# GpSimd per-tile Newton chains for the layernorm reciprocal square roots and the inverse norm: their internal synchronisation

A Trainium2 kernel in raw Bass, reviewed for correctness before it was run.

## The reference

~~~python
import numpy as np
import jax
import jax.numpy as jnp
def _softmax(x, axis=-1):
    return jax.nn.softmax(x, axis=axis)
def _gelu(x):
    return jax.nn.gelu(x, approximate=True)
def _silu(x):
    return jax.nn.silu(x)
def _sigmoid(x):
    return jax.nn.sigmoid(x)
def _layernorm(x, axis=-1, eps=1e-05):
    m = jnp.mean(x, axis=axis, keepdims=True)
    v = jnp.var(x, axis=axis, keepdims=True)
    return (x - m) / jnp.sqrt(v + eps)
def _scatter_add(tgt, idx, src, axis=0):
    return tgt.at[idx].add(src)
def _segment_sum(src, seg, n):
    return jax.ops.segment_sum(src, seg, n)
kernel_name = 'mk_perceiver_d1_seqx_r4_4e488f'
def setup_inputs(seed: int=0):
    np.random.seed(seed)
    _w = jnp.asarray
    def _rec_inputs():
        import jax
        import jax.numpy as jnp
        _rk = jax.random.key(seed)
        x = 7.22e-05 + 1 * jax.random.normal(jax.random.fold_in(_rk, 1), (64, 32, 256), jnp.float32)
        _lenS = 32 - jax.random.randint(jax.random.fold_in(_rk, 7), (64,), 0, max(1, 32 // 4) + 1, jnp.int32)
        _lenS2 = 257 - jax.random.randint(jax.random.fold_in(_rk, 8), (64,), 0, max(1, 257 // 4) + 1, jnp.int32)
        _ctx_768P = jax.random.normal(jax.random.fold_in(_rk, 11), (64, 16, 192), jnp.float32)
        _ctx_768c = jax.random.dirichlet(jax.random.fold_in(_rk, 511), 0.3 * jnp.ones((16,), jnp.float32), (64, 257))
        _ctx_768t = jnp.einsum('bsk,bkd->bsd', _ctx_768c, _ctx_768P)
        _ctx_768t = _ctx_768t * jax.lax.rsqrt(jnp.mean(jnp.square(_ctx_768t)) + 1e-12) * 0.953939
        ctx_768 = 3.88148e-05 + 0.999967 * (_ctx_768t + 0.3 * jax.random.normal(jax.random.fold_in(_rk, 611), (64, 257, 192), jnp.float32))
        _validS = jnp.arange(32)[None, :] < _lenS[:, None]
        _validS2 = jnp.arange(257)[None, :] < _lenS2[:, None]
        _causal = jnp.tril(jnp.ones((32, 32), dtype=bool))
        mask_BxS_bf1 = jnp.ones((64, 32), dtype=bool)
        mask_BxS2_bf1 = jnp.ones((64, 257), dtype=bool)
        return (x, ctx_768, mask_BxS_bf1, mask_BxS2_bf1)
    x, ctx_768, mask_BxS_bf1, mask_BxS2_bf1 = _rec_inputs()
    def _L0_xattn_setup():
        import jax, jax.numpy as jnp
        import numpy as np
        B, T, DT, G, DV = (16, 128, 256, 144, 192)
        H, DH = (4, 32)
        INNER = H * DH
        HID = 4 * DT
        N_STATE = 64
        K_TOP = 32
        def layernorm(x, g, b, eps=1e-05):
            m = x.mean(-1, keepdims=True)
            v = x.var(-1, keepdims=True)
            return (x - m) * jax.lax.rsqrt(v + eps) * g + b
        def s4d(x, log_dt, A_re, A_im, C_re, C_im, D_skip):
            Bb, L, D = x.shape
            dt = jnp.exp(log_dt)
            A = A_re + 1j * A_im
            C = C_re + 1j * C_im
            dtA = dt[:, None] * A
            dC = C * (jnp.exp(dtA) - 1.0) / A
            powers = jnp.exp(dtA[:, :, None] * jnp.arange(L))
            K = 2.0 * jnp.einsum('dn,dnl->dl', dC, powers).real
            n = 2 * L
            Kf = jnp.fft.rfft(K, n=n, axis=-1)
            xf = jnp.fft.rfft(x, n=n, axis=1)
            y = jnp.fft.irfft(xf * Kf.T[None], n=n, axis=1)[:, :L]
            return y + x * D_skip
        key = jax.random.key(seed)
        ks = jax.random.split(key, 16)
        s = 0.02
        inp = {'x_text': jax.random.normal(ks[0], (B, T, DT), jnp.float32), 'x_vision': jax.random.normal(ks[1], (B, G, DV), jnp.float32), 'text_mask': jnp.ones((B, T), bool), 'vision_mask': jnp.ones((B, G), bool), 'Wq': jax.random.normal(ks[2], (DT, INNER), jnp.float32) * s, 'Wk': jax.random.normal(ks[3], (DV, INNER), jnp.float32) * s, 'Wv': jax.random.normal(ks[4], (DV, DT), jnp.float32) * s, 'W_film_in': jax.random.normal(ks[5], (DT, 2 * DT), jnp.float32) * s, 'b_film_in': jnp.zeros((2 * DT,), jnp.float32), 'W_film_out': jax.random.normal(ks[6], (DT, 2 * DT), jnp.float32) * s, 'b_film_out': jnp.zeros((2 * DT,), jnp.float32), 'g_norm_in': jnp.ones((DT,), jnp.float32), 'b_norm_in': jnp.zeros((DT,), jnp.float32), 'g_norm_out': jnp.ones((DT,), jnp.float32), 'b_norm_out': jnp.zeros((DT,), jnp.float32), 'g_ffn': jnp.ones((DT,), jnp.float32), 'b_ffn': jnp.zeros((DT,), jnp.float32), 'W1': jax.random.normal(ks[7], (DT, HID), jnp.float32) * s, 'b1': jnp.zeros((HID,), jnp.float32), 'W2': jax.random.normal(ks[8], (HID, DT), jnp.float32) * s, 'b2': jnp.zeros((DT,), jnp.float32), 'log_dt': jnp.log(0.001) + jax.random.uniform(ks[9], (DT,), jnp.float32) * (jnp.log(0.1) - jnp.log(0.001)), 'A_re': -0.5 * jnp.ones((DT, N_STATE), jnp.float32), 'A_im': jnp.tile(jnp.pi * jnp.arange(N_STATE, dtype=jnp.float32), (DT, 1)), 'C_re': jax.random.normal(ks[10], (DT, N_STATE), jnp.float32) * 0.5 ** 0.5, 'C_im': jax.random.normal(ks[11], (DT, N_STATE), jnp.float32) * 0.5 ** 0.5, 'D_skip': jax.random.normal(ks[12], (DT,), jnp.float32), 'mod_gate': jnp.array(0.5, jnp.float32)}
        return inp
    _L0_xattn_all = _L0_xattn_setup()
    _L0_xattn_in = {k: v for k, v in _L0_xattn_all.items() if k in ('Wq', 'Wk', 'Wv', 'W_film_in', 'b_film_in', 'W_film_out', 'b_film_out', 'g_norm_in', 'b_norm_in', 'g_norm_out', 'b_norm_out', 'g_ffn', 'b_ffn', 'W1', 'b1', 'W2', 'b2', 'log_dt', 'A_re', 'A_im', 'C_re', 'C_im', 'D_skip', 'mod_gate')}
    del _L0_xattn_all
    def _L0_attn_setup():
        import jax, jax.numpy as jnp
        import numpy as np
        D_MODEL = 256
        HEADS = 16
        SCALE = float(np.sqrt(D_MODEL / HEADS))
        key = jax.random.key(seed)
        ks = jax.random.split(key, 5)
        B, S, D = (4, 512, D_MODEL)
        q = jax.random.normal(ks[0], (B, S, D), dtype=jnp.float32)
        init = 0.02
        wq = jax.random.normal(ks[1], (D, D), dtype=jnp.float32) * init
        wk = jax.random.normal(ks[2], (D, D), dtype=jnp.float32) * init
        wv = jax.random.normal(ks[3], (D, D), dtype=jnp.float32) * init
        wo = jax.random.normal(ks[4], (D, D), dtype=jnp.float32) * init
        return {'q': q, 'wq': wq, 'wk': wk, 'wv': wv, 'wo': wo}
    _L0_attn_all = _L0_attn_setup()
    _L0_attn_in = {k: v for k, v in _L0_attn_all.items() if k in ('wq', 'wk', 'wv', 'wo')}
    del _L0_attn_all
    def _L0_ffn_setup():
        import jax, jax.numpy as jnp
        import numpy as np
        D_MODEL = 256
        D_FF = 1024
        N_EXPERTS = 8
        D_EXPERT = D_FF // N_EXPERTS
        TOP_K = 2
        LB_WEIGHT = 0.01
        B, S = (4, 512)
        def _top_k_softmax(logits, k):
            vals, _ = jax.lax.top_k(logits, k)
            thresh = vals[..., -1:]
            masked = jnp.where(logits >= thresh, logits, -jnp.inf)
            return jax.nn.softmax(masked, axis=-1)
        key = jax.random.key(seed)
        ks = jax.random.split(key, 8)
        x = jax.random.normal(ks[0], (B, S, D_MODEL), dtype=jnp.float32)
        w1 = jax.random.normal(ks[1], (N_EXPERTS, D_MODEL, D_EXPERT), dtype=jnp.float32) * (1.0 / np.sqrt(D_MODEL))
        b1 = jnp.zeros((N_EXPERTS, D_EXPERT), dtype=jnp.float32)
        w2 = jax.random.normal(ks[2], (N_EXPERTS, D_EXPERT, D_MODEL), dtype=jnp.float32) * (1.0 / np.sqrt(D_EXPERT))
        b2 = jnp.zeros((N_EXPERTS, D_MODEL), dtype=jnp.float32)
        centroids = jax.random.normal(ks[3], (N_EXPERTS, D_MODEL), dtype=jnp.float32) * 0.02
        w_route = jax.random.normal(ks[4], (N_EXPERTS, D_MODEL), dtype=jnp.float32) * (1.0 / np.sqrt(D_MODEL))
        return {'x': x, 'w1': w1, 'b1': b1, 'w2': w2, 'b2': b2, 'centroids': centroids, 'w_route': w_route}
    _L0_ffn_all = _L0_ffn_setup()
    _L0_ffn_in = {k: v for k, v in _L0_ffn_all.items() if k in ('w1', 'b1', 'w2', 'b2', 'centroids', 'w_route')}
    del _L0_ffn_all
    return {'x': x, 'ctx_768': ctx_768, 'mask_BxS_bf1': mask_BxS_bf1, 'mask_BxS2_bf1': mask_BxS2_bf1, 'L0_xattn_Wq': _L0_xattn_in['Wq'], 'L0_xattn_Wk': _L0_xattn_in['Wk'], 'L0_xattn_Wv': _L0_xattn_in['Wv'], 'L0_xattn_W_film_in': _L0_xattn_in['W_film_in'], 'L0_xattn_b_film_in': _L0_xattn_in['b_film_in'], 'L0_xattn_W_film_out': _L0_xattn_in['W_film_out'], 'L0_xattn_b_film_out': _L0_xattn_in['b_film_out'], 'L0_xattn_g_norm_in': _L0_xattn_in['g_norm_in'], 'L0_xattn_b_norm_in': _L0_xattn_in['b_norm_in'], 'L0_xattn_g_norm_out': _L0_xattn_in['g_norm_out'], 'L0_xattn_b_norm_out': _L0_xattn_in['b_norm_out'], 'L0_xattn_g_ffn': _L0_xattn_in['g_ffn'], 'L0_xattn_b_ffn': _L0_xattn_in['b_ffn'], 'L0_xattn_W1': _L0_xattn_in['W1'], 'L0_xattn_b1': _L0_xattn_in['b1'], 'L0_xattn_W2': _L0_xattn_in['W2'], 'L0_xattn_b2': _L0_xattn_in['b2'], 'L0_xattn_log_dt': _L0_xattn_in['log_dt'], 'L0_xattn_A_re': _L0_xattn_in['A_re'], 'L0_xattn_A_im': _L0_xattn_in['A_im'], 'L0_xattn_C_re': _L0_xattn_in['C_re'], 'L0_xattn_C_im': _L0_xattn_in['C_im'], 'L0_xattn_D_skip': _L0_xattn_in['D_skip'], 'L0_xattn_mod_gate': _L0_xattn_in['mod_gate'], 'L0_attn_wq': _L0_attn_in['wq'], 'L0_attn_wk': _L0_attn_in['wk'], 'L0_attn_wv': _L0_attn_in['wv'], 'L0_attn_wo': _L0_attn_in['wo'], 'L0_ffn_w1': _L0_ffn_in['w1'], 'L0_ffn_b1': _L0_ffn_in['b1'], 'L0_ffn_w2': _L0_ffn_in['w2'], 'L0_ffn_b2': _L0_ffn_in['b2'], 'L0_ffn_centroids': _L0_ffn_in['centroids'], 'L0_ffn_w_route': _L0_ffn_in['w_route']}
def reference(x, ctx_768, mask_BxS_bf1, mask_BxS2_bf1, L0_xattn_Wq, L0_xattn_Wk, L0_xattn_Wv, L0_xattn_W_film_in, L0_xattn_b_film_in, L0_xattn_W_film_out, L0_xattn_b_film_out, L0_xattn_g_norm_in, L0_xattn_b_norm_in, L0_xattn_g_norm_out, L0_xattn_b_norm_out, L0_xattn_g_ffn, L0_xattn_b_ffn, L0_xattn_W1, L0_xattn_b1, L0_xattn_W2, L0_xattn_b2, L0_xattn_log_dt, L0_xattn_A_re, L0_xattn_A_im, L0_xattn_C_re, L0_xattn_C_im, L0_xattn_D_skip, L0_xattn_mod_gate, L0_attn_wq, L0_attn_wk, L0_attn_wv, L0_attn_wo, L0_ffn_w1, L0_ffn_b1, L0_ffn_w2, L0_ffn_b2, L0_ffn_centroids, L0_ffn_w_route):
    import jax
    import jax.numpy as jnp
    def _L0_xattn_ref(x_text, x_vision, text_mask, vision_mask, Wq, Wk, Wv, W_film_in, b_film_in, W_film_out, b_film_out, g_norm_in, b_norm_in, g_norm_out, b_norm_out, g_ffn, b_ffn, W1, b1, W2, b2, log_dt, A_re, A_im, C_re, C_im, D_skip, mod_gate):
        import jax, jax.numpy as jnp
        import numpy as np
        B, T, DT, G, DV = (16, 128, 256, 144, 192)
        H, DH = (4, 32)
        INNER = H * DH
        HID = 4 * DT
        N_STATE = 64
        K_TOP = 32
        def layernorm(x, g, b, eps=1e-05):
            m = x.mean(-1, keepdims=True)
            v = x.var(-1, keepdims=True)
            return (x - m) * jax.lax.rsqrt(v + eps) * g + b
        def s4d(x, log_dt, A_re, A_im, C_re, C_im, D_skip):
            Bb, L, D = x.shape
            dt = jnp.exp(log_dt)
            A = A_re + 1j * A_im
            C = C_re + 1j * C_im
            dtA = dt[:, None] * A
            dC = C * (jnp.exp(dtA) - 1.0) / A
            powers = jnp.exp(dtA[:, :, None] * jnp.arange(L))
            K = 2.0 * jnp.einsum('dn,dnl->dl', dC, powers).real
            n = 2 * L
            Kf = jnp.fft.rfft(K, n=n, axis=-1)
            xf = jnp.fft.rfft(x, n=n, axis=1)
            y = jnp.fft.irfft(xf * Kf.T[None], n=n, axis=1)[:, :L]
            return y + x * D_skip
        Bb, Tt, D = x_text.shape
        Gg = x_vision.shape[1]
        Q = (x_text @ Wq).reshape(Bb, Tt, H, DH)
        K = (x_vision @ Wk).reshape(Bb, Gg, H, DH)
        scores = jnp.einsum('bthd,bghd->bhtg', Q, K) / np.sqrt(DH).astype(np.float32)
        scores = jnp.where(vision_mask[:, None, None, :], scores, -jnp.inf)
        topv, topi = jax.lax.top_k(scores, K_TOP)
        probs = jax.nn.softmax(topv, axis=-1)
        bi = jnp.arange(Bb)[:, None, None, None]
        hi = jnp.arange(H)[None, :, None, None]
        ti = jnp.arange(Tt)[None, None, :, None]
        attn = jnp.zeros_like(scores).at[bi, hi, ti, topi].set(probs)
        attn_mean = attn.mean(axis=1)
        V = x_vision @ Wv
        c_t = jnp.einsum('btg,bgd->btd', attn_mean, V)
        c_t = c_t * text_mask[..., None]
        x = layernorm(x_text, g_norm_in, b_norm_in)
        scale_in, shift_in = jnp.split(c_t @ W_film_in + b_film_in, 2, axis=-1)
        x = x * (1.0 + mod_gate * scale_in) + mod_gate * shift_in
        y = s4d(x, log_dt, A_re, A_im, C_re, C_im, D_skip)
        scale_out, shift_out = jnp.split(c_t @ W_film_out + b_film_out, 2, axis=-1)
        y = y * (1.0 + mod_gate * scale_out) + mod_gate * shift_out
        xt = x_text + y
        h = layernorm(xt, g_ffn, b_ffn)
        h = jax.nn.gelu(h @ W1 + b1, approximate=False) @ W2 + b2
        xt = xt + h
        return layernorm(xt, g_norm_out, b_norm_out)
    def _L0_attn_ref(q, wq, wk, wv, wo):
        import jax, jax.numpy as jnp
        import numpy as np
        D_MODEL = 256
        HEADS = 16
        SCALE = float(np.sqrt(D_MODEL / HEADS))
        B, S, D = q.shape
        Q = jnp.einsum('bsd,ed->bse', q, wq)
        K = jnp.einsum('bsd,ed->bse', q, wk)
        V = jnp.einsum('bsd,ed->bse', q, wv)
        scores = jnp.einsum('bqe,bke->bqk', Q, K) / SCALE
        attn = jax.nn.softmax(scores, axis=-1)
        out = jnp.einsum('bqk,bke->bqe', attn, V)
        out = jnp.transpose(out, (0, 2, 1)).reshape(B, S, D)
        return jnp.einsum('bsd,ed->bse', out, wo)
    def _L0_ffn_ref(x, w1, b1, w2, b2, centroids, w_route):
        import jax, jax.numpy as jnp
        import numpy as np
        D_MODEL = 256
        D_FF = 1024
        N_EXPERTS = 8
        D_EXPERT = D_FF // N_EXPERTS
        TOP_K = 2
        LB_WEIGHT = 0.01
        B, S = (4, 512)
        def _top_k_softmax(logits, k):
            vals, _ = jax.lax.top_k(logits, k)
            thresh = vals[..., -1:]
            masked = jnp.where(logits >= thresh, logits, -jnp.inf)
            return jax.nn.softmax(masked, axis=-1)
        eps = 1e-12
        x_norm = x / jnp.maximum(jnp.linalg.norm(x, axis=-1, keepdims=True), eps)
        c_norm = centroids / jnp.maximum(jnp.linalg.norm(centroids, axis=-1, keepdims=True), eps)
        cos_scores = jnp.einsum('bsd,ed->bse', x_norm, c_norm)
        route_scores = jnp.einsum('bsd,ed->bse', x, w_route)
        logits = cos_scores + route_scores
        gates = _top_k_softmax(logits, TOP_K)
        h = jax.nn.gelu(jnp.einsum('bsd,edh->bseh', x, w1) + b1, approximate=False)
        expert_out = jnp.einsum('bseh,ehd->bsed', h, w2) + b2
        out = jnp.einsum('bse,bsed->bsd', gates, expert_out)
        return out
    x = x + _L0_xattn_ref(_layernorm(x, axis=-1), ctx_768, mask_BxS_bf1, mask_BxS2_bf1, L0_xattn_Wq, L0_xattn_Wk, L0_xattn_Wv, L0_xattn_W_film_in, L0_xattn_b_film_in, L0_xattn_W_film_out, L0_xattn_b_film_out, L0_xattn_g_norm_in, L0_xattn_b_norm_in, L0_xattn_g_norm_out, L0_xattn_b_norm_out, L0_xattn_g_ffn, L0_xattn_b_ffn, L0_xattn_W1, L0_xattn_b1, L0_xattn_W2, L0_xattn_b2, L0_xattn_log_dt, L0_xattn_A_re, L0_xattn_A_im, L0_xattn_C_re, L0_xattn_C_im, L0_xattn_D_skip, L0_xattn_mod_gate)
    x = x + _L0_attn_ref(_layernorm(x, axis=-1), L0_attn_wq, L0_attn_wk, L0_attn_wv, L0_attn_wo)
    x = x + _L0_ffn_ref(_layernorm(x, axis=-1), L0_ffn_w1, L0_ffn_b1, L0_ffn_w2, L0_ffn_b2, L0_ffn_centroids, L0_ffn_w_route)
    return x
_drawn_inputs = setup_inputs
def setup_inputs(seed=0):
    import zlib
    import numpy as np
    out = dict(_drawn_inputs(seed))
    spreads = {'L0_xattn_b_film_in': (0.0, 0.1),
     'L0_xattn_b_film_out': (0.0, 0.1),
     'L0_xattn_g_norm_in': (1.0, 0.2),
     'L0_xattn_b_norm_in': (0.0, 0.1),
     'L0_xattn_g_norm_out': (1.0, 0.2),
     'L0_xattn_b_norm_out': (0.0, 0.1),
     'L0_xattn_g_ffn': (1.0, 0.6),
     'L0_xattn_b_ffn': (0.0, 0.657),
     'L0_xattn_b1': (0.0, 0.314),
     'L0_xattn_b2': (0.0, 0.1),
     'L0_xattn_A_re': (-0.5, 0.6),
     'L0_ffn_b1': (0.0, 0.307),
     'L0_ffn_b2': (0.0, 0.1)}
    factors = {'L0_xattn_Wq': 12.839,
     'L0_xattn_Wk': 12.005,
     'L0_attn_wq': 4.899,
     'L0_attn_wk': 4.533,
     'L0_xattn_W_film_out': 2.785}
    for name, (base, spread) in spreads.items():
        noise = np.random.default_rng([zlib.crc32(name.encode()), seed]).standard_normal(out[name].shape)
        drawn = base * np.exp(spread * noise) if base else spread * noise
        out[name] = jnp.asarray(drawn.astype(out[name].dtype))
    for name, factor in factors.items():
        out[name] = (out[name] * factor).astype(out[name].dtype)
    return out
~~~

## The kernel before

This version passed the check below.

Parts that the change does not touch are left out, as marked.

~~~python
from contextlib import ExitStack
import numpy as np
import concourse.bass as bass
from concourse import mybir
from concourse.alu_op_type import AluOpType as ALU
F32 = mybir.dt.float32
I32 = mybir.dt.int32
U8 = mybir.dt.uint8
ACT = mybir.ActivationFunctionType
AXX = mybir.AxisListType.X
ET = mybir.EngineType
NB, T, D = 64, 32, 256
G, DV = 257, 192
H, DH = 4, 32
TOPK, NS = 32, 64
HID, NE = 1024, 8
BT = 128 // T
NT = NB // BT
EPS = 1e-5
SCALE = float(1.0 / np.sqrt(np.float32(DH)))
TAKEN = -3.0e38
MASKED = 1.0e30
MAGIC = 12582912.0
RSQRT0 = float(0x5F3759DF)
TWO_PI = 2 * np.pi
PI_HI = 6.28125
PI_LO = float(TWO_PI - 6.28125)
PI_IN = 3.1415925
WEXP = [0, 1, 2, 3, 4, 5, 6, 7, 8, 16, 24, 0, 8, 16, 24, 1]
NP, NPOW = 11, len(WEXP)
# ... lines 31 to 52 left out
def build(nc, d, out):
    with ExitStack() as ctx:
        def sb(name, shape, dt=F32):
            return ctx.enter_context(nc.sbuf_tensor(name, shape, dt))
        def pb(name):
            return ctx.enter_context(nc.psum_tensor(name, [128, 512], F32))
        def sem(name):
            return ctx.enter_context(nc.semaphore(name))
        mask_dram = nc.dram_tensor("mask_scratch", [NT, BT * G], F32, kind="Internal").ap()
        any_dram = nc.dram_tensor("any_scratch", [NB, 1], F32, kind="Internal").ap()
# ... lines 63 to 184 left out
        one0 = sb("one0", [1, T])
        dskip = sb("dskip", [1, D])
        dft_k = sb("dft_k", [128, 3, 128])
        bn_x = sb("bn_x", [128, 2, 6])
        var_x = sb("var_x", [128, 2, NT])
        wff = s4c[:, :, :].rearrange("p (k a) b -> p k (a b)", k=2)
        brow2 = sb("brow2", [65, 3 * D])
        gin = sb("gin", [128, D])
        bin_ = sb("bin", [128, D])
        mgate = sb("mgate", [128, 1])
        film_t = sb("film_t", [128, D])
        gffn = sb("gffn", [128, 2])
        bffn = sb("bffn", [128, 2])
        b1raw = sb("b1raw", [128, HID // 128])
        awq = e_w1[:, 0, 0:2 * D].rearrange("p (a b) -> p a b", a=2)
        awk = e_w1[:, 0, 2 * D:4 * D].rearrange("p (a b) -> p a b", a=2)
        wvT = e_w1[:, 1, 0:2 * DV].rearrange("p (a b) -> p a b", a=2)
        cent = sb("cent", [NE, D])
        cent2 = prob[0:NE, 0, 0:D]
        cent_s = sb("cent_s", [NE, 1])
        cent_r = sb("cent_r", [NE, 1])
        vm8 = sb("vm8", [NB, G], U8)
        valid = prob[0:NB, 1, :]
        vm = sb("vm", [NB, G])
        anyv = sb("anyv", [NB, 3])
        anyb = sb("anyb", [128, NB])
        tm8 = sb("tm8", [128, NB], U8)
        S = [pb("S0"), pb("S1")]
        PA = pb("PA")
        B0, B1 = pb("B0"), pb("B1")
        C0 = pb("C0")
        D0, D1 = pb("D0"), pb("D1")
        names = ("ld_w ld_film ld_s4 ld_cent ld_any scratch_out ld_dt fills chain_v chain_g a_sq a_rec ca uu_v prod_g "
                 "bnx_done rsx_done setup_dt setup_ang setup_mul setup_exp setup_turn setup_red setup_sin setup_prod kt_mm kt_sb kf_mm kf_sb "
                 "film_mm film_sb b1_mm ld_w2 qkw_mm qkw_sb cent_ss cent_rs cent_n cent_t setup_v tm_ready "
                 "xln_v xT_mm xT_a qT_mm qT_a qk_mm qk_a sc_mm mr1_v nmax_v exp_a prob_v rsum_v wsel_g am_mm am_a amT_mm amT_a z_mm z_v zT_mm zT_a "
                 "fin_mm xf_v fwd_mm had_v inv_mm y_a y_mm xt_v st0_v rs0_g xtb_g hn_v hT_mm hT_a w1a_mm w1b_mm ga_a gb_a h2_mm xt2_v st1_v rs1_g "
                 "xb_g x1_v st2_v rs2_g xl2_v xT2_mm xT2_a v_mm v_a s_mm nmaxc_v pc_a pt_v r_mm r_a o2_mm x2_v st3_v rs3_g inorm_g "
                 "xl3_v xT3_mm xT3_a lg_mm dots_a nbest_v ed_a gate_v gT_mm gT_a e1a_mm e1b_mm g2a_a g2b_a eo_mm acc_v fin_v").split()
        s = {n: sem(n) for n in names}
        chains = {n: sem("self_" + n) for n in "tm g0 g1 g2 g3 len bn0 bn1 bn2 bn3 top taken u xhat xf logit best pg rsd yb rsc pn pT".split()}
        passed_v, passed_g = sem("passed_v"), sem("passed_g")
        ld_x = [sem(f"ld_x{k}") for k in range(4)]
        ld_ctx = [sem("ld_ctx0"), sem("ld_ctx1")]
        st_out = [sem("st_out0"), sem("st_out1")]
        LD_DT, LD_CENT, LD_S4, LD_FILM, LD_W, LD_W2 = 16 * 6, 16 * 13, 16 * 8, 16 * 8, 16 * 17, 16 * 3
        LOOP0 = 5
        LOOPS = (NT - LOOP0) // 2 * 2
        def tiles(base, first):
            return [Tile(base, first - k) if not isinstance(base, int) or 0 <= first - k < NT else None for k in range(4)]
        def next_tile(a):
            return None if not a or (a.static and a.n == NT - 1) else Tile(a.base, a.c + 1)
        def run(engine, step):
            for n in range(1, LOOP0):
                step(*tiles(0, n))
            with nc.Fori(0, LOOPS - 1, 2, engines=(engine,)) as base:
                for n in range(2):
                    step(*tiles(base, LOOP0 + n))
            for n in range(LOOP0 + LOOPS, NT + 3):
                step(*tiles(0, n))
        block = ctx.enter_context(nc.Block())
        @block.sync
        def _(sp):
            def load(dst, src, to):
                sp.dma_start(dst, src).then_inc(s[to], 16)
            load(logdt[:, :], d["log_dt"].broadcast_to([128, D]), "ld_dt")
            for k in range(2):
                for half in range(2):
                    load(s4[NS * half:NS * half + NS, k, :], d[("A_re", "A_im")[k]], "ld_dt")
            load(phase[:, :], d["phase"], "ld_dt")
            for k in range(4):
                sp.dma_start(x_all[:, 4 * k:4 * k + 4, :], d["x"][:, 4 * k:4 * k + 4, :]).then_inc(ld_x[k], 16)
            load(vm8[:, :], d["vmask"], "ld_cent")
            load(ident[:, :], d["ident"], "ld_cent")
            load(cent[:, :], d["cent"], "ld_cent")
            load(sel[:, :], d["sel"], "ld_cent")
            load(wq[:, :, :], d["Wq"], "ld_cent")
            for h in range(H):
                load(tm8[T * h:T * h + T, :], d["tmaskT"], "ld_cent")
            sp.wait_ge(s["fills"], 1)
            for h in range(H):
                load(wk_pad[DH * h:DH * h + DH, h, :], d["WkT"][DH * h:DH * h + DH, :], "ld_cent")
            sp.wait_ge(s["setup_v"], 1)
            load(mask_dram.rearrange("a (b g) -> (a b) g", b=BT), vm[:, :], "scratch_out")
            load(any_dram, anyv[:, 2:3], "scratch_out")
            sp.wait_ge(s["scratch_out"], 32)
            load(anyb[:, :], any_dram.rearrange("b o -> o b").broadcast_to([128, NB]), "ld_any")
            late_loads = [
                (wvT, d["WvT"], "ld_film"), (wff[:, :, 0:2 * D], d["W_film_in"], "ld_film"), (wff[:, :, 2 * D:4 * D], d["W_film_out"], "ld_film"),
                (brow[64:65, 0:2 * D], d["b_film_in"], "ld_film"), (brow[64:65, 2 * D:4 * D], d["b_film_out"], "ld_film"),
                (gin[:, :], d["g_norm_in"].broadcast_to([128, D]), "ld_film"), (bin_[:, :], d["b_norm_in"].broadcast_to([128, D]), "ld_film"),
                (mgate[:, :], d["mod_gate"].broadcast_to([128, 1]), "ld_film"),
                (dft_x[:, :, :], d["dft_x"], "ld_w"), (dft_y[:, :, :], d["dft_y"], "ld_w"), (block_mask[:, :, :], d["block_mask"], "ld_w"),
                (w1[:, :, :], d["W1"], "ld_w"), (b1raw[:, :], d["b1"], "ld_w"), (gffn[:, :], d["g_ffn"], "ld_w"), (bffn[:, :], d["b_ffn"], "ld_w"),
                (b2[:, :], d["b2"].broadcast_to([128, D]), "ld_w"), (gout[:, :], d["g_norm_out"].broadcast_to([128, D]), "ld_w"),
                (bout[:, :], d["b_norm_out"].broadcast_to([128, D]), "ld_w"), (awq, d["awq"], "ld_w"), (awk, d["awk"], "ld_w"),
                (wv_w[:, :, :], d["awvT"], "ld_w"), (wo_w[:, :, :], d["awoT"], "ld_w"), (route[:, :, 0:NE], d["routeT"], "ld_w"),
                (e_b1[:, :], d["e_b1"], "ld_w"), (e_b2[:, :], d["e_b2"], "ld_w"),
            ]
            def step(a, b, c, dd):
                if a:
                    wait(sp, s["z_v"], a.count(1, -1))
                    at = ld_ctx[a.p]
                    sp.dma_start(ctx_t1[a.p][:, :, :], d["ctxT1"][a.n]).then_inc(at, 16)
                    sp.dma_start(ctx_t2[a.p][0:64, :, :], d["ctxT2"][a.n]).then_inc(at, 16)
                    sp.dma_start(ctx_t2[a.p][64:65, :, :], mask_dram[a.n].rearrange("(o b g) -> o b g", o=1, b=BT)).then_inc(at, 16)
                    sp.dma_start(ctx_n[a.p][:, :, :, :], d["ctx_n"][a.n]).then_inc(at, 16)
                    for k in range(BT):
                        sp.dma_start(ctx_l[a.p][T * k:T * k + T, :], d["ctx_l"][a.n, k].broadcast_to([T, DV])).then_inc(at, 16)
                if dd:
                    wait(sp, s["fin_v"], dd.count(1, 1))
                    sp.dma_start(out[dd.n], out_sb[dd.p][:, :]).then_inc(st_out[dd.p], 16)
            step(Tile(0, 0), None, None, None)
            for k, n in enumerate(("C_re", "C_im")):
                for half in range(2):
                    load(s4[NS * half:NS * half + NS, 2 + k, :], d[n], "ld_s4")
            load(hot[:, :], d["hot"], "ld_s4")
            load(one0[:, :], d["one0"], "ld_s4")
            load(dskip[:, :], d["D_skip"], "ld_s4")
            load(dft_k[:, :, :], d["dft_k"], "ld_s4")
            for dst, src, to in late_loads:
                load(dst, src, to)
            step(Tile(0, 1), None, None, None)
            sp.wait_ge(s["qkw_mm"], 1)
            load(e_w1[:, :, :], d["e_w1"], "ld_w2")
            sp.wait_ge(s["prod_g"], 1)
            sp.wait_ge(s["setup_prod"], 3)
            load(w2, d["W2"], "ld_w2")
            load(e_w2, d["e_w2"], "ld_w2")
            for n in range(1, LOOP0):
                step(Tile(0, n + 1), None, None, Tile(0, n - 3) if n >= 3 else None)
            with nc.Fori(0, LOOPS - 1, 2, engines=(ET.SP,)) as base:
                for n in range(2):
                    step(Tile(base, LOOP0 + n + 1), None, None, Tile(base, LOOP0 + n - 3))
            for n in range(LOOP0 + LOOPS, NT + 3):
                step(Tile(0, n + 1) if n + 1 < NT else None, None, None, Tile(0, n - 3))
            for p in range(2):
                sp.wait_ge(st_out[p], 16 * NT // 2)
        N_CTX = 16 * (4 + BT)
        @block.gpsimd
        def _(pool):
            ts, tt = nc.gpsimd.tensor_scalar, nc.gpsimd.tensor_tensor
            count = [0]
            def link(ins):
                ins.then_inc(s["chain_g"], 1)
                count[0] += 1
                pool.wait_ge(s["chain_g"], count[0])
            def newton(w, h, y, t, link):
                link(ts(y.bitcast(I32), w.bitcast(I32), -0.5, RSQRT0, ALU.mult, ALU.add))
                for k in range(3):
                    link(ts(t, y, y, h, ALU.mult, ALU.mult))
                    last = ts(y, t, 1.5, y, ALU.add, ALU.mult)
                    if k < 2:
                        link(last)
                return last
            def newton_wide(w, y, h, t):
                link(ts(h, w, -0.5, None, ALU.mult))
                link(ts(y.bitcast(I32), w.bitcast(I32), -0.5, RSQRT0, ALU.mult, ALU.add))
                for k in range(3):
                    link(tt(t, y, y, ALU.mult))
                    link(tt(t, t, h, ALU.mult))
                    link(ts(t, t, 1.5, None, ALU.add))
                    last = tt(y, y, t, ALU.mult)
                    if k < 2:
                        link(last)
                return last
            nc.gpsimd.memset(wk_pad[:, :, :], 0.0).then_inc(s["fills"], 1)
            pool.wait_ge(s["fills"], 1)
            nc.gpsimd.memset(qk2[64:65, :, :, :], 1.0).then_inc(s["fills"], 1)
            nc.gpsimd.memset(zT2[64:65, :], 1.0).then_inc(s["fills"], 1)
            pool.wait_ge(s["fills"], 3)
            are, aim, cre, cim = (s4[:, k, :] for k in range(4))
            over_re, over_im, part, square = out_sb[0][:, :], out_sb[1][:, :], amT[:, :, :].rearrange("p a b -> p (a b)"), am[:, 0:D]
            pool.wait_ge(s["ld_dt"], LD_DT)
            link(tt(part, are, are, ALU.mult))
            link(tt(square, aim, aim, ALU.mult))
            tt(square, square, part, ALU.add).then_inc(s["a_sq"], 1)
            pool.wait_ge(s["bnx_done"], 1)
            var_all = mean_x[:, :, 1]
            link(ts(var_x[:, 0, :], var_all, EPS, None, ALU.add))
            link(ts(var_x[:, 1, :], var_all, 1.0 + EPS, EPS * EPS, ALU.mult, ALU.add))
            newton_wide(var_x[:, :, :].rearrange("p a b -> p (a b)"), rs_x[:, :, :].rearrange("p a b -> p (a b)"), nw_h[:, :], nw_t[:, :]).then_inc(s["rsx_done"], 1)
            pool.wait_ge(s["cent_ss"], 1)
            newton_wide(cent_s[:, :], cent_r[:, :], nw_h[0:NE, 0:1], nw_t[0:NE, 0:1]).then_inc(s["cent_rs"], 1)
            pool.wait_ge(s["tm_ready"], 1)
            pool.wait_ge(s["ld_s4"], LD_S4)
            pool.wait_ge(s["a_rec"], 1)
            link(tt(over_re, cre, are, ALU.mult))
            link(tt(over_im, cim, aim, ALU.mult))
            link(tt(over_re, over_re, over_im, ALU.add))
            link(tt(over_im, cim, are, ALU.mult))
            link(tt(part, cre, aim, ALU.mult))
            link(tt(over_im, over_im, part, ALU.subtract))
            link(tt(over_re, over_re, square, ALU.mult))
            tt(over_im, over_im, square, ALU.mult).then_inc(s["ca"], 1)
            def links(name, tile, n):
                k = [0]
                def link(ins):
                    ins.then_inc(chains[name], 1)
                    k[0] += 1
                    wait_apart(pool, chains[name], tile.count(n, k[0]), passed_g)
                return link
            def norm(k, tile):
                wait_apart(pool, s[f"st{k}_v"], tile.count(1, 1), passed_g)
                w, h, y, t = (var_in[k][:, i:i + 1] for i in range(4))
                v = mv[k][:, 1:2]
                link = links(f"g{k}", tile, 8)
                link(ts(h, v, EPS, -0.5, ALU.add, ALU.mult))
                link(ts(w, v, EPS, None, ALU.add))
                newton(w, h, rstd[k][:, 0:1], t, link).then_inc(s[f"rs{k}_g"], 1)
            def length(tile):
                w, h, y, t = (var_in[3][:, i:i + 1] for i in range(4))
                v = mv[3][:, 1:2]
                wait_apart(pool, s["rs3_g"], tile.count(1, 1), passed_g)
                link = links("len", tile, 9)
                link(ts(h, v, -0.5, None, ALU.mult))
                link(newton(v, h, y, t, link))
                link(ts(t, rstd[3][:, 0:1], w, y, ALU.mult, ALU.mult))
                ts(inorm[:, :], t, float(D) ** -0.5, 1e12, ALU.mult, ALU.min).then_inc(s["inorm_g"], 1)
            def step(a, b, c, dd):
                def weights(t, q):
                    wait_apart(pool, chains["tm"], t.count(1, 1), passed_g)
                    wait_apart(pool, s["rsum_v"], t.count(2, q + 1), passed_g)
                    wait_apart(pool, s["am_mm"], t.count(1, 0), passed_g)
                    for k in (2 * q, 2 * q + 1):
                        nc.gpsimd.tensor_scalar(wsel[:, k, :], sel[:, :], rsum_row[:, k:k + 1], tm_tile[:, k:k + 1], ALU.mult, ALU.mult).then_inc(s["wsel_g"], 1)
                if b:
                    weights(b, 1)
                if a:
                    wait_apart(pool, s["wsel_g"], a.count(4, 0), passed_g)
                    nc.gpsimd.tensor_copy(tm_tile[:, :], text_m[:, bass.ds(a.n * BT, BT)]).then_inc(chains["tm"], 1)
                if c:
                    wait_apart(pool, s["x1_v"], c.count(1, 0), passed_g)
                    nc.gpsimd.tensor_tensor(xb_c[:, :], x_all[:, c.n, :], bout[:, :], ALU.add).then_inc(s["xb_g"], 1)
                    norm(1, c)
                    norm(2, c)
                if b:
                    norm(0, b)
                    nc.gpsimd.tensor_tensor(xt_b[:, :], xt[:, :], b2[:, :], ALU.add).then_inc(s["xtb_g"], 1)
                if c:
                    norm(3, c)
                    length(c)
                if a:
                    weights(a, 0)
            step(*tiles(0, 0))
            pool.wait_ge(s["uu_v"], 1)
            tt(ang[:, 24:32, :], expw[:, 0:8, :], uu[:, 3, :].rearrange("p (o b) -> p o b", o=1).broadcast_to([128, 8, D]), ALU.mult).then_inc(s["prod_g"], 1)
            pool.wait_ge(s["kf_sb"], 1)
            pool.wait_ge(s["ld_w"], LD_W)
            run(ET.Pool, step)
        @block.scalar
        def _(act):
            A = nc.scalar.activation
            def copy(dst, src, done):
                A(dst, src, ACT.Copy).then_inc(s[done], 1)
            def gelus(dst, half, bank, bias, mm, done, tile):
                wait(act, s[mm], tile.count(1, 1))
                for k in range(4 * half, 4 * half + 4):
                    ins = A(dst[:, k, :], bank[:, 128 * (k % 4):128 * (k % 4) + 128], ACT.Gelu, bias=bias[:, k:k + 1])
                ins.then_inc(s[done], 1)
            def transposed(a):
                wait(act, s["xT_mm"], a.count(1, 1))
                copy(xT[:, :], PA[:, 0:D], "xT_a")
            def query(a):
                wait(act, s["qT_mm"], a.count(1, 1))
                copy(qT[:, :], PA[:, D:D + 128], "qT_a")
            def keyed(a):
                wait(act, s["qk_mm"], a.count(1, 1))
                A(qk1[:, :, :, :].rearrange("p b h t -> p h b t"), S[0][:, :].rearrange("p (h b t) -> p h b t", h=H, b=BT), ACT.Copy)
                A(qk2[0:64, :, :, :].rearrange("p b h t -> p h b t"), S[1][0:64, :].rearrange("p (h b t) -> p h b t", h=H, b=BT), ACT.Copy).then_inc(s["qk_a"], 1)
            def step(a, b, c, dd, setup=None):
                one = lambda t: t.count(1, 1)
                following = next_tile(a)
                def exps(q):
                    for k in range(2):
                        wait(act, s["mr1_v"], a.count(4, 2 * q + k + 1))
                        A(expo[:, 2 * q + k, :], S[k][:, 0:G], ACT.Exp, bias=nmax[:, 2 * q + k:2 * q + k + 1], scale=SCALE).then_inc(s["exp_a"], 1)
                if dd:
                    wait(act, s["xT3_mm"], one(dd))
                    copy(xT3[:, :], D0[:, 0:D], "xT3_a")
                    wait(act, s["lg_mm"], one(dd))
                    copy(dots[:, :], D0[:, D:D + 2 * NE], "dots_a")
                if b:
                    wait(act, s["am_mm"], one(b))
                    copy(am[:, :], PA[:, 0:G], "am_a")
                    wait(act, s["amT_mm"], one(b))
                    copy(amT[:, :, :].rearrange("p a b -> p (a b)"), PA[:, 0:256], "amT_a")
                if a:
                    exps(0)
                if setup:
                    setup()
                if dd:
                    wait(act, s["nbest_v"], one(dd))
                    A(e_d[:, :], logit[:, :], ACT.Exp, bias=nbest[:, :]).then_inc(s["ed_a"], 1)
                if b:
                    wait(act, s["zT_mm"], one(b))
                    A(zT1[:, :], PA[:, 256:384], ACT.Copy)
                    A(zT2[0:64, :], PA[0:64, 384:512], ACT.Copy).then_inc(s["zT_a"], 1)
                if dd:
                    wait(act, s["gT_mm"], one(dd))
                    copy(gateT[:, :], PA[0:NE, 0:128], "gT_a")
                    gelus(act2, 0, D1, e_b1, "e1a_mm", "g2a_a", dd)
                    gelus(act2, 1, D0, e_b1, "e1b_mm", "g2b_a", dd)
                if c:
                    wait(act, s["xT2_mm"], one(c))
                    copy(xT2[:, :], C0[:, 0:D], "xT2_a")
                if a:
                    exps(1)
                if b:
                    wait(act, s["inv_mm"], one(b))
                    copy(yb[:, :], B0[:, D:2 * D], "y_a")
                if c:
                    wait(act, s["v_mm"], one(c))
                    A(xmT[:, :], C0[:, D:2 * D], ACT.Copy)
                    copy(v_c[:, :], C0[:, 0:D], "v_a")
                    wait(act, s["nmaxc_v"], one(c))
                    A(p_c[:, :], C0[:, D:D + T], ACT.Exp, bias=nmax_c[:, :], accum_out=sum_c[:, :]).then_inc(s["pc_a"], 1)
                if following:
                    transposed(following)
                if c:
                    wait(act, s["r_mm"], one(c))
                    A(r_c[:, :, :, :].rearrange("p j b t -> p b j t"), C0[:, D:2 * D].rearrange("p (b j t) -> p b j t", b=BT, j=2), ACT.Copy).then_inc(s["r_a"], 1)
                if following:
                    query(following)
                if b:
                    wait(act, s["hT_mm"], one(b))
                    copy(hT[:, :], B0[:, 0:D], "hT_a")
                if following:
                    keyed(following)
                if b:
                    gelus(act1, 0, B1, b1, "w1a_mm", "ga_a", b)
                    gelus(act1, 1, B0, b1, "w1b_mm", "gb_a", b)
            act.wait_ge(s["ld_dt"], LD_DT)
            A(logdt[:, :], logdt[:, :], ACT.Exp).then_inc(s["setup_dt"], 1)
            act.wait_ge(s["setup_ang"], 1)
            for j, power in enumerate(WEXP):
                A(ang[:, j, :], s4a[:, 1, :], ACT.Copy, scale=float(power)).then_inc(s["setup_mul"], 1)
            act.wait_ge(s["setup_mul"], NPOW)
            A(ang[:, NPOW:NPOW + NP, :], ang[:, 0:NP, :], ACT.Identity, scale=1 / TWO_PI, bias=phase[:, 0:1])
            A(ang[:, NPOW + NP:2 * NPOW, :], ang[:, NP:NPOW, :], ACT.Identity, scale=1 / TWO_PI, bias=phase[:, 1:2]).then_inc(s["setup_turn"], 1)
            for j, power in enumerate(WEXP):
                ins = A(expw[:, j, :], s4a[:, 0, :], ACT.Exp, scale=float(power))
            ins.then_inc(s["setup_exp"], 1)
            def sines():
                act.wait_ge(s["setup_red"], 1)
                A(ang[:, 0:NP, :], ang[:, 0:NP, :], ACT.Sin, bias=phase[:, 2:3])
                A(ang[:, NP:NPOW, :], ang[:, NP:NPOW, :], ACT.Sin, bias=phase[:, 3:4]).then_inc(s["setup_sin"], 1)
            transposed(Tile(0, 0))
            query(Tile(0, 0))
            keyed(Tile(0, 0))
            step(*tiles(0, 0), sines)
            act.wait_ge(s["kt_mm"], 1)
            copy(kern_t[:, :], PA[:, 0:D], "kt_sb")
            act.wait_ge(s["kf_mm"], 1)
            for k in range(2):
                A(kern_f[:, k, :], D1[:, k * D:(k + 1) * D], ACT.Copy)
            copy(kern_f[:, 2, :], D0[:, 0:D], "kf_sb")
            run(ET.Activation, step)
        @block.vector
        def _(dve):
            V = nc.vector
            n_chain = [0]
            def link(ins):
                ins.then_inc(s["chain_v"], 1)
                n_chain[0] += 1
                dve.wait_ge(s["chain_v"], n_chain[0])
            dve.wait_ge(s["setup_dt"], 1)
            V.tensor_tensor(s4a[:, 0, :], logdt[:, :], s4[:, 0, :], ALU.mult)
            V.tensor_tensor(s4a[:, 1, :], logdt[:, :], s4[:, 1, :], ALU.mult).then_inc(s["setup_ang"], 1)
            for t in range(NT):
                if t % 4 == 0:
                    dve.wait_ge(ld_x[t // 4], 16)
                link(V.bn_stats(bn_x[:, t % 2, :], x_all[:, t, :]))
                ins = V.bn_aggr(mean_x[:, t, :], bn_x[:, t % 2, :])
            ins.then_inc(s["bnx_done"], 1)
            dve.wait_ge(s["ld_cent"], LD_CENT)
            link(V.tensor_copy(valid, vm8[:, :]))
            V.tensor_scalar(vm[:, :], valid, MASKED, -MASKED, ALU.mult, ALU.add)
            link(V.reduce_max(anyv[:, 0:1], valid, AXX))
            link(V.reciprocal(anyv[:, 1:2], anyv[:, 0:1]))
            V.tensor_tensor(anyv[:, 2:3], anyv[:, 0:1], anyv[:, 1:2], ALU.mult).then_inc(s["setup_v"], 1)
            link(V.tensor_tensor(cent2[:, :], cent[:, :], cent[:, :], ALU.mult))
            V.reduce_sum(cent_s[:, :], cent2[:, :], AXX).then_inc(s["cent_ss"], 1)
            dve.wait_ge(s["a_sq"], 1)
            V.reciprocal(am[:, 0:D], am[:, 0:D]).then_inc(s["a_rec"], 1)
            dve.wait_ge(s["setup_turn"], 1)
            turn = ang[:, NPOW:2 * NPOW, :]
            link(V.tensor_scalar(turn, turn, MAGIC, -MAGIC, ALU.add, ALU.add))
            def reduce_angles():
                link(V.scalar_tensor_tensor(ang[:, 0:NPOW, :], turn, -PI_HI, ang[:, 0:NPOW, :], ALU.mult, ALU.add))
                link(V.scalar_tensor_tensor(ang[:, 0:NPOW, :], turn, -PI_LO, ang[:, 0:NPOW, :], ALU.mult, ALU.add))
                V.tensor_scalar(ang[:, 0:NP, :], ang[:, 0:NP, :], phase[:, 5:6], phase[:, 6:7], ALU.min, ALU.max)
                V.tensor_scalar(ang[:, NP:NPOW, :], ang[:, NP:NPOW, :], phase[:, 7:8], phase[:, 8:9], ALU.min, ALU.max).then_inc(s["setup_red"], 1)
            def film_bias():
                dve.wait_ge(s["ld_film"], LD_FILM)
                r = slice(64, 65)
                link(V.tensor_scalar(brow2[r, 0:D], brow[r, 0:D], mgate[r, :], 1.0, ALU.mult, ALU.add))
                V.tensor_tensor(film2[r, 0:D], brow2[r, 0:D], gin[r, :], ALU.mult)
                link(V.tensor_tensor(brow2[r, D:2 * D], brow2[r, 0:D], bin_[r, :], ALU.mult))
                V.scalar_tensor_tensor(film2[r, D:2 * D], brow[r, D:2 * D], mgate[r, :], brow2[r, D:2 * D], ALU.mult, ALU.add)
                V.tensor_scalar(film2[r, 2 * D:3 * D], brow[r, 2 * D:3 * D], mgate[r, :], 1.0, ALU.mult, ALU.add)
# ... lines 586 to 625 left out
            def other_weights():
# ... lines 627 to 634 left out
                dve.wait_ge(s["kf_sb"], 1)
            def stats(k, src, tile, done):
                V.bn_stats(bn[k][:, :], src).then_inc(chains[f"bn{k}"], 1)
                wait_apart(dve, chains[f"bn{k}"], tile.count(1, 1), passed_v)
                V.bn_aggr(mv[k][:, :], bn[k][:, :]).then_inc(s[done], 1)
            def norm_input(t):
# ... lines 641 to 643 left out
            TOP_AT = ((0, 4, 6, 8), (2, 10, 12, 14))
# ... lines 645 to 833 left out
        def _(pe):
            MM, TR = nc.tensor.matmul, nc.tensor.transpose
# ... lines 836 to 1075 left out
def _constants():
# ... lines 1077 to 1079 left out
    C, S = np.cos(ph), -np.sin(ph)
# ... lines 1081 to 1091 left out
    return {
        "ident": np.eye(128, dtype=f),
        "sel": np.tile(np.eye(T, dtype=f), (H, 1)),
# ... lines 1095 to 1097 left out
        "dft_k": np.stack([np.tile(m.T, (4, BT)) for m in fk], 1).astype(f),
# ... lines 1099 to 1104 left out
def kernel(**inputs):
# ... lines 1106 to 1141 left out
    aps = {k[3:]: nc.dram_tensor(k, v.shape, mybir.dt.from_np(v.dtype), kind="ExternalInput").ap() for k, v in arrays.items()}
    out = nc.dram_tensor("out", (NT, 128, D), F32, kind="ExternalOutput").ap()
# ... lines 1144 to 1147 left out
~~~

## The change

GpSimd turns each tile's variance into 1/sqrt(var + eps) with a bit-trick seed and three Newton steps, once for each of four normalisations, and `length` derives the router's inverse row norm in the same way. These are short chains of [128,1] instructions on a single in-order queue. The change lets the instructions of a chain issue back to back instead of stalling on a semaphore after each one. Each linked instruction still increments its chain semaphore, and the final results are still published through `rs{k}_g` and `inorm_g`.

~~~diff
--- before.py
+++ after.py
@@ -381,9 +381,8 @@
                 k = [0]
                 def link(ins):
                     ins.then_inc(chains[name], 1)
                     k[0] += 1
-                    wait_apart(pool, chains[name], tile.count(n, k[0]), passed_g)
                 return link
             def norm(k, tile):
                 wait_apart(pool, s[f"st{k}_v"], tile.count(1, 1), passed_g)
                 w, h, y, t = (var_in[k][:, i:i + 1] for i in range(4))
~~~

## The check

The check is the build for the chip, then a run in the instruction-level simulator with its race detector on. The run must end, and the outputs must be finite and agree with the reference within bounds. The ways it can end:

A. it passes
B. a data race: two accesses to the same memory (SBUF, PSUM or DRAM) that nothing orders, a PSUM bank conflict among them
C. a semaphore race: a wait that different increments can meet, or an increment or clear that is not ordered with a wait and can change what the wait sees
D. deadlock or hang: instructions wait on each other for ever, whether the build finds the cycle, the simulator stops, or the run times out
E. NaN or inf turns up in an output or on the way
F. wrong values: finite, but they differ from the reference by more than the check allows
G. a read of memory that was never written or still holds another tile's data, or an access out of bounds
H. the build refuses the kernel: no space, an operand or instruction that the hardware rules do not allow, or a check of the builder such as low-precision accumulation
I. the chip stops the program with an error

## The review, before the run

**What changes.** `links(name, tile, n)` serves `norm(0..3)` (chains `g0`..`g3`) and `length` (chain `len`). Its inner `link` now only does `ins.then_inc(chains[name], 1)`. The set-up code uses a different `link`, which still waits on `chain_g`, so `newton_wide` and the `over_re`/`over_im` products are unaffected.

**Dependences inside one chain (highest risk).** In `norm`, all operands are columns of `var_in[k]`, plus `rstd[k][:, 0:1]` as `y` and the input `mv[k][:, 1:2]` as `v`. The sequence is:
1. `ts(h, v, EPS, -0.5, ...)` writes `h`.
2. `ts(w, v, EPS, None, ...)` writes `w`.
3. `ts(y.bitcast(I32), w.bitcast(I32), ...)` reads `w`, written by the instruction just before it.
4. `ts(t, y, y, h, ALU.mult, ALU.mult)` reads `y` both as the tensor and as a pointer scalar, and reads `h`.
5. `ts(y, t, 1.5, y, ...)` reads `t` and overwrites `y`. Steps 4 and 5 run three times.

Nearly every adjacent pair from step 2 onward is a read after write, and the loop adds write-after-read and write-after-write on `y` and `t`. Before the change, a wait for `tile.count(n, k[0])` separated each pair. Nothing does now: the only remaining wait in `norm` is on `st{k}_v` at the top, which orders DVE's `mv[k]` and nothing inside the chain.

`length` is the same. It waits once on `rs3_g`, then runs nine linked instructions over `var_in[3]`, followed by `ts(inorm[:, :], t, ...)`, which reads `t` straight after it is written.

**Does queue order suffice?** The Trainium skill's GPSIMD page says completion gates whatever waits on an instruction's semaphore and does not hold back the next Pool instruction. Its measured stale case concerns partitions owned by another core. Here each partition stays on its own core, so silicon may well give the right numbers. That is the best argument for passing.

The rest of the kernel argues that the checker wants a semaphore edge:
- `length` waits on Pool's own `rs3_g`.
- `weights` waits on Pool's own `chains["tm"]`.
- The `tm_tile` copy waits on Pool's own `wsel_g`, only to protect a write after a read.
- DVE's `stats` waits on its own `chains["bn{k}"]` between `bn_stats` and `bn_aggr`.

No same-engine read after write without such a wait appears in the rest of the code shown.

**First place reached.** Step 0 has only tile `a`, so no `norm` runs. Step 1 has `b` = tile 0 and calls `norm(0, b)`. The write of `var_in[0][:, 0:1]` and its read by the Newton seed have no edge between them. Every later norm repeats this.

**Semaphore counts.** `norm` makes 2 + 1 + 3 + 2 = 8 increments, matching `links(..., 8)`. `length` makes 1 + 6 + 1 + 1 = 9, matching `links(..., 9)`. With the waits gone, nothing shown waits on `g0`..`g3` or `len`, so no ambiguous wait arises there. `passed_g` is only handed to `wait_apart` in the code shown.

**Deadlock.** Removing waits adds no cycle, and `rs0_g`..`rs3_g` and `inorm_g` are still incremented once per tile.

**Cross-engine order.** Consumers of `rstd` and `inorm` still have the final increments. `xb_c` and `wsel` keep their own waits, and `xt_b` still comes behind the `st0_v` wait in `norm(0, b)`.

**Numerics, shapes, space.** The arithmetic is unchanged. If instructions execute in program order in the simulator, values equal the earlier version's, so F and E could follow only from stale reads. Nothing is allocated or resized, and no operand changes.

**Least trusted place.** The `w`, `y`, `t` chain in `newton` as called from `norm` and `length`.

Chances: A 14, B 78, C 2, D 1, E 1, F 1, G 1, H 1, I 1.
Forecast: B

## The result

The version failed with a data race.

~~~text
RaceCondition: Single-core race (core 0)
READ(var_in0) without proper synchronization with prior op WRITE(var_in0) which is Pool instruction #58, but this READ is only synchronized with Pool instructions through #55.
Prior Instruction I-407 :  PL TensorScalarPtr out=[dt.float32@var_in0_set:[[4, 128], [1, 1]]] in=[dt.float32@mv0_set+1:[[2, 128], [1, 1]], 0.00001] op0=AluOpType.add reverse0=False op1=AluOpType.bypass reverse1=False apply_transpose=False is_tensor_scalar_addr=False is_scalar_tensor_tensor=False is_tensor_tensor_scan=False negate_second_output=False  update:S[self_g0]++1
Current Instruction I-408 :  PL TensorScalarPtr out=[dt.int32@rstd0_set:[[1, 128], [1, 1]]] in=[dt.int32@var_in0_set:[[4, 128], [1, 1]], -0.5, 1597463007] op0=AluOpType.mult reverse0=False op1=AluOpType.add reverse1=False apply_transpose=False is_tensor_scalar_addr=False is_scalar_tensor_tensor=False is_tensor_tensor_scan=False negate_second_output=False  update:S[self_g0]++1
~~~

## Why

**The fault.** The deletion of `wait_apart(pool, chains[name], tile.count(n, k[0]), passed_g)` leaves the `link` in `links` with only `ins.then_inc(chains[name], 1)`. Each linked instruction of a Newton chain still announces its completion, but nothing shown waits for the announcement. `norm` and `length` are built from dependent instructions, so their intermediate reads are no longer ordered after the writes that feed them.

**Mapping the message to the code.**
- I-407 adds 0.00001 to `mv0_set+1` and writes `var_in0_set` at offset 0. This is `link(ts(w, v, EPS, None, ALU.add))` in `norm(0, b)`, with `w` as column 0 of `var_in[0]`.
- I-408 reads the same column as int32 with -0.5 and 1597463007, which is 0x5F3759DF, and writes `rstd0_set`. This is the seed line of `newton`.
- Both carry `update:S[self_g0]++1`, which is `chains["g0"]`.

**Which trip.** `step(*tiles(0, 0))` has only `a`, so no norm runs. In step 1, `a` is tile 1 and `b` is tile 0. The Pool order there is:
1. the two `wsel` instructions of `weights(b, 1)`
2. the `tm_tile` copy
3. the write of `h`
4. the write of `w`
5. the seed

If `w` is #58, the second `wsel` instruction is #55. Reading `count(4, 0)` for tile 1 as 4, the copy's wait on `wsel_g` needs four increments, and that `wsel` instruction makes the fourth. So the Pool engine is known to be synchronised with itself exactly through #55, as the message says. The wait on `st0_v` brings nothing later than that. Step 2 has a `c`, so `norm(1, c)` would come before `norm(0, b)`. The report therefore fits step 1. The absolute number 58 is not reproduced by counting the visible Pool instructions; the difference of three is what matches.

**The rest of the chain.** The tool stops at the first pair. By the same reading, these are also unordered:
- each `t` against the `y` and `h` it reads
- each new `y` against the `t` it reads
- the `t` and `inorm` lines of `length`

No run shows these separately.

**Repair.** Put the deleted line back. This restores the version before, which passed the check with it. It is a cure and not a silencing: Pool waits on a semaphore that the producing instruction raises on completion, so the read starts after the write.

A slightly smaller form would drop the wait after `h` in `norm` alone. The wait after `w`, for a count of two, covers both writes, and `h` is first read later. That form is not run. The waits after `w` and after every later linked instruction have a dependent successor and must stay, or be replaced by something that orders the same pairs.

**What has nothing to do with it.** The waits on `st{k}_v` and `rs3_g`, the final increments of `rs{k}_g` and `inorm_g`, and the set-up chain on `chain_g` are unchanged. They order other pairs. The counts 8 and 9 passed to `links` are also right.

**Not settled.** The bodies of `wait_apart` and `Tile.count` are left out, so the counts above rest on how they are called. Whether the values would have come out wrong was never reached.

## On a chip

This is not settled. The Trainium skill's GPSIMD page says a Pool instruction's completion does not hold back the next one, but its measured stale read is of partitions another core wrote, while every operand here is one column per partition and stays on its own core. Nothing shown measures a core reading back its own write from the instruction just before, so harm on silicon is possible but unproven.

## The review in hindsight

The review forecast B, and the tool reported that. What decided it was listing the operands of `norm` and `newton` in issue order, then asking which wait stood between "`ts(w, v, EPS, None, ...)` writes `w`" and the seed that reads it. It found only the `st{k}_v` wait, which orders DVE against Pool and nothing inside the chain.

It also located the failure: step 0 has no norm, step 1 runs `norm(0, b)`, and the pair named was the write of `var_in[0][:, 0:1]` and its read by the Newton seed. That is the reported pair.

The strongest argument for passing, that each partition stays on its own core, was kept as a statement about silicon. It was weighed against the kernel's own habit of waiting on Pool's `tm`, `wsel_g` and `rs3_g`, and that habit was the right guide to what the checker demands. No real flaw shows in the part of the review the run tested.

## What to carry to other kernels

When a change removes waits inside a chain on one engine, TensorE apart, list each instruction's reads and writes in issue order and find a wait or an explicit drain that covers every dependent pair. The race detector did not accept queue order on Pool as synchronisation. An increment that nobody waits on orders nothing, so a surviving `then_inc` is no evidence of safety. A wait at the head of a chain and a signal at its end protect the neighbours outside the chain, not the steps in between.
